# A change to a kernel

A Trainium2 kernel in Tile for eight cores. Each change is traced through the code before it is run; then its result is given, and at the end why.

## The inputs

From the reference program:

~~~python
kernel_name = 'mk_sandwich_d1_jaxref_r4_2397e0'
~~~

The reference program's inputs, by name, type and shape, before any split over the cores:

~~~text
L0_attn_h_t: bfloat16 [4, 2048, 512]
L0_attn_Wc: bfloat16 [512, 128]
L0_attn_bc: bfloat16 [128]
L0_attn_Wcq: bfloat16 [128, 512]
L0_attn_bcq: bfloat16 [512]
L0_attn_Wqr: bfloat16 [128, 256]
L0_attn_bqr: bfloat16 [256]
L0_attn_Wckv: bfloat16 [512, 128]
L0_attn_bckv: bfloat16 [128]
L0_attn_Wck: bfloat16 [128, 512]
L0_attn_bck: bfloat16 [512]
L0_attn_Wkr: bfloat16 [512, 256]
L0_attn_bkr: bfloat16 [256]
L0_attn_Wv: bfloat16 [128, 512]
L0_attn_bv: bfloat16 [512]
L0_attn_Wo: bfloat16 [512, 512]
L0_attn_bo: bfloat16 [512]
L0_ffn_gate_w: bfloat16 [64, 512]
L0_ffn_gate_up_proj: bfloat16 [64, 512, 384]
L0_ffn_down_proj: bfloat16 [64, 192, 512]
L0_ffn_shared_gate_w: bfloat16 [384, 512]
L0_ffn_shared_up_w: bfloat16 [384, 512]
L0_ffn_shared_down_w: bfloat16 [512, 384]
~~~

## The kernel

This version passes the check below. Parts that the changes do not touch are left out, as marked.

~~~python
import numpy as np
import ml_dtypes
import concourse.bass as bass
import concourse.tile as tile
from concourse import mybir
from concourse.libnrt import get_dma_mask_from_physical, logical_to_physical_core_id, PhysicalAddress
BF = mybir.dt.bfloat16
F32 = mybir.dt.float32
I32 = mybir.dt.int32
ALU = mybir.AluOpType
ACTF = mybir.ActivationFunctionType
AX = mybir.AxisListType
GROUPS = [list(range(8))]
BIG = 1e15
SCALER = 1.0 / float(np.sqrt(48.0))
P = 128
NT = 8
# ... lines 18 to 22 left out
    return {
        "L0_ffn_gate_up_proj": (c8, None, None),
        "L0_ffn_down_proj": (c8, None, None),
    }
def _consts():
    bf = ml_dtypes.bfloat16
    c = {}
    c["ident"] = np.eye(128)
    ind = np.zeros((128, 16, 4))
    for X in range(2):
# ... lines 33 to 49 stand in the diff
    c["slt"] = np.triu(np.ones((128, 128)), 1)
    c["iota"] = np.tile(np.arange(256.0), (128, 1))
    c["ones"] = np.ones((128, 128))
    seg = np.ones((128, 8, 64))
    seg[:, :, 0] = 0
    c["seg"] = seg.reshape(128, 512)
    seg16 = np.ones((128, 32, 16))
    seg16[:, :, 0] = 0
    c["seg16"] = seg16.reshape(128, 512)
    c["pcol"] = np.arange(128.0).reshape(128, 1)
    names, off, parts = {}, 0, []
    for k, v in c.items():
# ... lines 62 to 84 stand in the diff
    send = nc.dram_tensor("send", [8, 4, CAP, ROW], BF)
    send_rows = send[:, :, :, :].rearrange("s j q f -> (s j q) f")
    part4 = part[0:8192, :].rearrange("(r w p) f -> r w p f", r=8, p=P)
    oag = nc.dram_tensor("oag", [8, NT, P, 512], BF)
    from contextlib import ExitStack
    with ExitStack() as st:
        cp = st.enter_context(tc.tile_pool(name="const", bufs=1))
        wp = st.enter_context(tc.tile_pool(name="w", bufs=1))
        bp = st.enter_context(tc.tile_pool(name="big", bufs=1))
        sp = st.enter_context(tc.tile_pool(name="sm", bufs=4))
        tp = st.enter_context(tc.tile_pool(name="tmp", bufs=3))
        ep = st.enter_context(tc.tile_pool(name="exp", bufs=2))
        pst = st.enter_context(tc.tile_pool(name="pst", bufs=2, space=bass.MemoryType.PSUM))
        ps = st.enter_context(tc.tile_pool(name="ps", bufs=6, space=bass.MemoryType.PSUM))
        def bank(shape=None):
            return ps.tile(shape or [P, 512], F32, name="pm", tag="ps")
        pid = nc.sync.partition_id()
        x_sb = bp.tile([P, NT, 512], BF, name="x_sb", tag="A0")
        xnT = bp.tile([P, 4, 1024], BF, name="xnT", tag="A1")
        for w in range(0, NT, 2):
            nc.sync.dma_start(out=x_sb[:, w:w + 2, :], in_=x_in[:, bass.ds(pid * 8 + w, 2), :])
        call = cp.tile([P, cdata.shape[1]], BF, name="call")
        nc.scalar.dma_start(out=call[:, 0:128], in_=cdram[:, 0:128])
        scol = cp.tile([P, 4], F32, name="scol")
        nc.scalar.dma_start(out=scol[:], in_=sdram[:, :])
        C = {k: call[:, o:o + n] for k, (o, n) in cn.items()}
        ident = C["ident"]
        def load(name, shape, src, eng=nc.sync):
# ... lines 113 to 125 stand in the diff
        WQ = wp.tile([P, 16, 64], BF, name="WQ", tag="WQ")
# ... lines 127 to 151 stand in the diff
        sdw = bp.tile([P, 4, 384], BF, name="sdw")
        nc.sync.dma_start(out=sdw[:], in_=g["shared_down_w"].rearrange("(c p) n -> p c n", p=P))
        zt = bp.tile([P, ROW], BF, name="zt")
        nc.gpsimd.memset(zt[:], 0.0)
        def transpose4(dst, src, n=4, rows=P, eng=None):
            pt = pst.tile([P, 4, 128], BF, name="pt", tag="pt")
            for j in range(n):
                nc.tensor.transpose(pt[:, j, 0:rows], src[0:rows, j * 128:(j + 1) * 128], ident[0:rows, 0:rows])
            (eng or nc.vector.tensor_copy)(dst, pt[:, 0:n, 0:rows])
        def act_copy(o, i):
            nc.scalar.activation(o, i, ACTF.Copy)
        def rstd_of(src, mv, rs):
            st6 = sp.tile([P, 6], F32, name="st6")
            nc.vector.bn_stats(st6[:], src)
            nc.vector.bn_aggr(mv, st6[:])
            ve = sp.tile([P, 1], F32, name="ve")
            nc.vector.tensor_scalar(ve[:], mv[:, 1:2], EPS, None, ALU.add)
            nc.gpsimd.tensor_tensor(rs, ve[:], scol[:, 2:3], ALU.pow)
# ... lines 170 to 232 stand in the diff
            nc.sync.dma_start(out=GU[:, e:e + 2, :, :], in_=g["gate_up_proj"][e:e + 2].rearrange("e (k p) n -> p e k n", p=P))
            nc.sync.dma_start(out=DN[0:96, e:e + 2, :, :], in_=g["down_proj"][e:e + 2].rearrange("e (k p) n -> p e k n", p=96))
# ... lines 235 to 297 stand in the diff
                for gi in range(16):
                    gg = g0 + gi
                    for h in range(2):
                        rr = slice(64 * h, 64 * h + 64)
# ... lines 302 to 338 stand in the diff
            for k in range(4):
                nc.tensor.matmul(pm[:], oT[:, k, :], Wo[:, k, :], start=(k == 0), stop=False)
            nc.tensor.matmul(pm[:], C["e0"], bob[:], start=False, stop=True)
            sd[w] = [pm]
        def w_sq(w):
            pm = sd[w][0]
            ss = sp.tile([P, 1], F32, name="ss")
            jk = tp.tile([P, 512], BF, name="jk", tag="yn")
            nc.scalar.activation(jk[:], pm[:], ACTF.Square, accum_out=ss[:])
            rs = sp.tile([P, 1], F32, name="rsa")
            act_rstd(rs[:], ss[:], 1.0 / 512)
            sd[w] = [pm, rs]
# ... lines 351 to 360 stand in the diff
            act_rstd(rs[:], sd[w][0][:, 1:2], 1.0)
            sd[w].append(rs)
        def w_x2(w):
            mv, rs = sd[w]
            nc.vector.tensor_scalar(x2[:, w, :], x1[:, w, :], mv[:, 0:1], rs[:], ALU.subtract, ALU.mult)
        def w_t4b(w):
            pt = pst.tile([P, 4, 128], BF, name="pt", tag="pt")
            for j in range(4):
                nc.tensor.transpose(pt[:, j, :], x2[:, w, j * 128:(j + 1) * 128], ident)
            sd[w] = [pt]
        def w_ev(w):
            act_copy(x2T[:, :, w * P:(w + 1) * P], sd[w][0][:])
        def w_gate(w):
            pl = bank([P, 64])
            for k in range(4):
                nc.tensor.matmul(pl[:], x2T[:, k, w * P:(w + 1) * P], gwT[:, k, :], start=(k == 0), stop=(k == 3))
            sd[w] = [pl]
        def w_max(w):
            pl = sd[w][0]
            t8 = sp.tile([P, 8], F32, name="t8")
            nc.vector.max(t8[:], pl[:])
            nm = sp.tile([P, 1], F32, name="nm")
            nc.vector.tensor_scalar(nm[:], t8[:, 0:1], -1.0, None, ALU.mult)
            sd[w] = [pl, t8, nm]
        def w_ex(w):
            pl, t8, nm = sd[w]
            ex = sp.tile([P, 64], F32, name="ex")
            sm = sp.tile([P, 1], F32, name="smm")
            nc.scalar.activation(ex[:], pl[:], ACTF.Exp, bias=nm[:], accum_out=sm[:])
            sd[w] = [pl, t8, ex, sm]
        def w_sel(w):
            pl, t8, ex, sm = sd.pop(w)
            ri = sp.tile([P, 1], F32, name="ri")
            nc.vector.reciprocal(ri[:], sm[:])
            exn = sp.tile([P, 64], F32, name="exn")
            nc.vector.tensor_scalar(exn[:], ex[:], ri[:], 1e-30, ALU.mult, ALU.max)
            nc.vector.scalar_tensor_tensor(Wsel[:, :, w, :], pl[:].rearrange("p (a b) -> p a b", a=8), t8[:, 5:6],
                                           exn[:].rearrange("p (a b) -> p a b", a=8), ALU.is_ge, ALU.mult)
        gwT = wp.tile([P, 4, 64], BF, name="gwT")
        sguT = wp.tile([P, 4, 768], BF, name="sguT")
        sdT = wp.tile([P, 3, 512], BF, name="sdT")
        def prep(c):
            if c == 0:
                transpose4(gwT[:], gw[:], rows=64, eng=act_copy)
            elif c < 7:
# ... lines 406 to 458 stand in the diff
            for c in range(3):
                pgu = [bank(), bank()]
                for u in range(2):
                    for k in range(4):
                        nc.tensor.matmul(pgu[u][:], sguT[:, k, (u * 3 + c) * 128:(u * 3 + c) * 128 + 128], x2T[:, k, sl], start=(k == 0), stop=(k == 3))
                sgs = tp.tile([P, 512], BF, name="sgs", tag="xn")
                nc.scalar.activation(sgs[:], pgu[0][:], ACTF.Silu)
                ups = tp.tile([P, 512], BF, name="ups", tag="yn")
                act_copy(ups[:], pgu[1][:])
                mul(hsT[:, c, sl], ups[:], sgs[:], ALU.mult)
        Wr = bp.tile([P, 8, 64], BF, name="Wr")
        with tc.collective(replica_groups=GROUPS, shared_outs=[xag[:, :, :, :], Wr[:]], sems=2) as cc:
            tot = 0
            for w in range(NT):
# ... lines 473 to 478 left out
        Rm = wp.tile([P, 8, 192], BF, name="Rm", tag="WQ")
        oh8 = wp.tile([P, 8, 128], BF, name="oh8", tag="WK")
# ... lines 481 to 484 left out
        nc.vector.tensor_tensor_scan(cl[:].rearrange("p e t -> p (e t)"), C["seg"], Mc[:].rearrange("p e t -> p (e t)"), 0.0, ALU.mult, ALU.add)
        pp = bank()
        tot8 = bp.tile([P, 8], BF, name="tot8")
        nc.vector.tensor_copy(tot8[:], cl[:, :, 63])
        nc.tensor.matmul(pp[:, 0:8], C["slt"], tot8[:], start=True, stop=True)
# ... lines 490 to 494 left out
        nc.vector.tensor_tensor(cend[:], cpf[:], tot8[:], ALU.add)
        lt8 = wp.tile([P, 8, 128], BF, name="lt8", tag="Wo")
        iob = C["iota"][:, 0:128].unsqueeze(1).to_broadcast([P, 8, 128])
        nc.vector.tensor_tensor(lt8[:], iob, cend[:].unsqueeze(2).to_broadcast([P, 8, 128]), ALU.is_lt)
        nc.vector.tensor_tensor(oh8[:], iob, cprev[:].unsqueeze(2).to_broadcast([P, 8, 128]), ALU.is_ge)
        nc.vector.tensor_tensor(Rm[:, :, 0:64], cl[:], cprev[:].unsqueeze(2).to_broadcast([P, 8, 64]), ALU.add)
        pr = [bank([P, 4, 128]), bank([P, 4, 128])]
        pbase = pst.tile([P, 8], F32, name="pbase", tag="pt")
# ... lines 503 to 506 left out
        for e4 in range(2):
            e0 = 4 * e4
            nc.vector.tensor_tensor(oh8[:, e0:e0 + 4, :], oh8[:, e0:e0 + 4, :], lt8[:, e0:e0 + 4, :], ALU.mult)
            for e in range(e0, e0 + 4):
                nc.tensor.matmul(pr[e4][:, e - e0, :], oh8[:, e, :], Rm[:, e, 0:128], start=True, stop=True)
                nc.tensor.matmul(pbase[:, e:e + 1], oh8[:, e, :], C["pcol"], start=True, stop=True)
            nc.vector.tensor_scalar(cnt[:, e0:e0 + 4, :], pr[e4][:, :, 0:64], scol[:, 0:1], None, ALU.is_le)
            nc.vector.tensor_reduce(loc[:, e0:e0 + 4], cnt[:, e0:e0 + 4, :], AX.X, ALU.add)
            nc.vector.scalar_tensor_tensor(idx[:, e0:e0 + 4], loc[:, e0:e0 + 4], 128.0, pbase[:, e0:e0 + 4], ALU.mult, ALU.add)
        Xe = bp.tile([P, 8 * 512 + 8 * ROW], BF, name="Xe", tag="s2")
# ... lines 517 to 527 left out
        for e4 in range(2):
            e0 = 4 * e4
# ... lines 530 to 543 left out
        nc.tensor.matmul(pq2[:, 32:64], C["ones"], qt[:], start=True, stop=True)
# ... lines 545 to 566 left out
        nc.vector.tensor_scalar(ovm[:], q1[:], CAP + 0.5, 65536.0, ALU.is_gt, ALU.mult)
        q1m = bp.tile([P, 8], F32, name="q1m")
        nc.vector.tensor_scalar(q1m[:], q1[:], 1.0, -1.0, ALU.max, ALU.add)
        nc.vector.tensor_tensor(q1m[:], q1m[:], ovm[:], ALU.add)
        ridx = bp.tile([P, 8], I32, name="ridx")
        nc.vector.scalar_tensor_tensor(ridx[:], tt[:], float(CAP), q1m[:], ALU.mult, ALU.add)
        lidx = bp.tile([P, 8], F32, name="lidx")
        nc.vector.scalar_tensor_tensor(lidx[:], loc[:], 128.0, pbase[:, 0:8], ALU.mult, ALU.add)
        oidx = bp.tile([P, 8], I32, name="oidx")
        nc.vector.scalar_tensor_tensor(oidx[:], lidx[:], 65536.0, ovm[:], ALU.add, ALU.subtract)
        scs = []
        XT8 = bp.tile([P, 8, 4, 128], BF, name="XT8", tag="s1")
        exq = {}
        def ex_t(e):
            transpose4(XT8[:, e, :, :], Xg[:, e, :], eng=None if e % 2 else act_copy)
        def ex_up(e):
            ph = bank([P, 4, 128])
# ... lines 584 to 586 left out
            sg = ep.tile([96, 2, 128], BF, name="sg")
            nc.scalar.activation(sg[:], ph[0:96, 0:2, :], ACTF.Silu)
            exq[e] = (ph, sg)
        def ex_mul(e):
            ph, sg = exq[e]
            hd = ep.tile([96, 2, 128], BF, name="hd")
            nc.vector.tensor_tensor(hd[:], ph[0:96, 2:4, :], sg[:], ALU.mult)
            exq[e] = hd
        def ex_down(e):
            hd = exq.pop(e)
            pd = bank()
            for k in range(2):
                nc.tensor.matmul(pd[:], hd[:, k, :], DN[0:96, e, k, :], start=(k == 0), stop=(k == 1))
            nc.vector.tensor_scalar(eo[:, e, 0:512], pd[:], wgt[:, e:e + 1], None, ALU.mult)
            sc = nc.gpsimd.indirect_dma_start(out=send_rows, out_offset=bass.IndirectOffsetOnAxis(ap=ridx[:, e:e + 1], axis=0),
                                              in_=eo[:, e, :], in_offset=None, bounds_check=8 * 4 * CAP - 1, oob_is_err=False)
            for prev in scs:
                tc.declare_no_dep(sc.ins, prev.ins, reason="every routed row has a row of its own")
            scs.append(sc)
        with tc.manual_schedule(engines={mybir.EngineType.DVE, mybir.EngineType.PE, mybir.EngineType.Activation}):
# ... lines 607 to 619 left out
        def shared_down(w):
            pf[w] = bank()
# ... lines 622 to 624 left out
            shared_down(w)
        recv = bp.tile([P, 4, 4, ROW], BF, name="recv", tag="s3")
        with tc.collective(replica_groups=GROUPS, shared_outs=[recv[:]], sems=4) as cc:
            incs = [cc.remote_dma_broadcast_einops(recv[:, j, :, :], send[:, j, :, :].rearrange("s (k i) f -> s k i f", k=4), remote_sem=cc.sems[j],
                                                   rearrange="R S k i f -> S (R i) k f") for j in range(4)]
            for j in range(4):
                cc.wait_inc(cc.sems[j], incs[j], acquire=[recv[:, j, :, :]])
        xo = bp.tile([P, NT, 512], BF, name="xo", tag="s1")
        ohcs = {}
# ... lines 634 to 640 stand in the diff
        flr = bp.tile([P, 8, 2], BF, name="flr")
        g0 = bp.tile([P, 8, 512], BF, name="ga0", tag="A0")
        g1 = bp.tile([P, 8, 512], BF, name="ga1", tag="A1")
        g2 = wp.tile([P, 3, 8, 512], BF, name="ga2", tag="GU")
        g3 = wp.tile([P, 2, 8, 512], BF, name="ga3", tag="DN")
        g4 = bp.tile([P, 8, 512], BF, name="ga4", tag="s5")
        ga = [g0[:], g1[:], g2[:, 0], g2[:, 1], g2[:, 2], g3[:, 0], g3[:, 1], g4[:]]
        with tc.collective(replica_groups=GROUPS, shared_outs=[g0[:], g1[:], g2[:], g3[:], g4[:], flr[:]], sems=9) as cc:
            nf = cc.remote_dma_broadcast_einops(flr[:], fl[:], remote_sem=cc.sems[8], repeat="R p f -> S p R f")
            cc.wait_inc(cc.sems[8], nf, acquire=[flr[:]])
            with tc.manual_schedule(engines={mybir.EngineType.DVE, mybir.EngineType.PE, mybir.EngineType.Activation}):
                onehot(0)
                onehot(1)
                for j in range(4):
                    mv = sp.tile([P, 2, 2], F32, name="mv2")
                    rs = sp.tile([P, 2, 1], F32, name="rs2")
                    nmr = sp.tile([P, 2, 1], F32, name="nmr")
                    for t in range(2):
# ... lines 659 to 661 left out
                        for k in range(4):
                            nc.tensor.matmul(pf[w][:], ohcs[j][:, k, t * 128:t * 128 + 128], recv[:, j, k, 0:512], start=False, stop=(k == 3))
                        st6 = sp.tile([P, 6], F32, name="st6")
                        nc.vector.bn_stats(st6[:], pf[w][:])
                        nc.vector.bn_aggr(mv[:, t, :], st6[:])
                    if j < 2:
                        onehot(j + 2)
                    act_rstd(rs[:], mv[:, :, 1:2], 1.0)
                    nc.vector.scalar_tensor_tensor(nmr[:], mv[:, :, 0:1], -1.0, rs[:], ALU.mult, ALU.mult)
                    for t in range(2):
                        w = 2 * j + t
                        yn = tp.tile([P, 512], BF, name="yn", tag="yn")
                        nc.scalar.activation(yn[:], pf[w][:], ACTF.Identity, scale=rs[:, t, :], bias=nmr[:, t, :])
                        nc.vector.tensor_tensor(xo[:, w, :], yn[:], x1[:, w, :], ALU.add)
            for arm in tc.SwitchCoreId([mybir.EngineType.Pool, mybir.EngineType.SP], n=128):
                me = arm.logical % 8
                dst = logical_to_physical_core_id(arm.logical - me, arm.node_id_4, trn_type="TRN2")
                full = get_dma_mask_from_physical(int(arm) % 128, dst)
                pa = PhysicalAddress.from_phys(dst)
                srcs = [logical_to_physical_core_id(arm.logical - me + r, arm.node_id_4, trn_type="TRN2") for r in range(8)]
                total = sum(bin(get_dma_mask_from_physical(q, dst)).count("1") for q in srcs)
                for w in range(NT):
                    cc.remote_dma(ga[w][:, me, :], xo[:, w, :], remote_sem=cc.sems[w], pid=pa.pnc, routing_id=pa.rid, dma_engine_mask=full)
                if me == 0:
                    for w in range(NT):
# ... lines 687 to 689 left out
        nc.vector.tensor_reduce(anyf[:], flr[0:1, :, :].rearrange("p r t -> p (r t)"), AX.X, ALU.max)
        fv = nc.values_load(anyf[0:1, 0:1], min_val=0, max_val=1)
        with tc.If(fv != 0):
            rt = bp.tile([P, NT, 512], BF, name="rt", tag="sgu")
            for c in range(4):
                nc.gpsimd.dma_start(out=part[c * 2048:(c + 1) * 2048, :].rearrange("(p j) f -> p j f", p=P),
                                    in_=zt[:, 0:512].unsqueeze(1).to_broadcast([P, 16, 512]))
            for e in range(8):
                nc.gpsimd.indirect_dma_start(out=part_rows, out_offset=bass.IndirectOffsetOnAxis(ap=oidx[:, e:e + 1], axis=0),
                                             in_=eo[:, e, 0:512], in_offset=None, compute_op=ALU.add, bounds_check=8191, oob_is_err=False)
            with tc.collective(replica_groups=GROUPS, shared_outs=[rt[:]], shared_ins=[part_rows], sems=1) as cc:
                tot = 0
                for w in range(NT):
                    tot += cc.remote_dma_broadcast_einops(rt[:, w, :], part4[:, w, :, :], remote_sem=cc.sems[0], reduce="R S p f -> S p f", op=ALU.add)
                cc.wait_inc(cc.sems[0], tot, acquire=[rt[:]], acquire_for_writing=[part_rows])
            for w in range(NT):
# ... lines 706 to 712 left out
                st6 = sp.tile([P, 6], F32, name="st6")
                mv = sp.tile([P, 2], F32, name="mv")
                rs = sp.tile([P, 1], F32, name="rs")
# ... lines 716 to 728 left out
~~~

## The check

Each version is built for the chip and then run in the instruction-level simulator with its race detector on. The run must end, and the outputs must be finite and agree with the reference within bounds. A version can fail by a data race, a semaphore race, a deadlock, NaN or inf, wrong values, a read of memory that it has not written, or a refusal by the build. The simulator fills memory that was never written with NaN and refuses most reads of bytes that still belong to an earlier tile. Tile gives a tile its slot at its first write; tiles of one tag take their slots in the order in which the code first writes them, while other ready work may be reordered; a deadlock over slots is found when the kernel is built.

## Change 1, to the kernel above

~~~diff
--- before.py
+++ after.py
@@ -33,17 +33,6 @@
         for r in range(4):
             ind[64 * X + 48 + r, :, r] = 1
     c["ind"] = ind.reshape(128, 64)
-    sel = np.zeros((128, 16, 64))
-    for h in range(16):
-        for d in range(16):
-            sel[(h % 6) * 16 + d, h, 32 + d] = 1
-        for r in range(4):
-            for r2 in range(4):
-                if r2 != r:
-                    sel[97 + r, h, 48 + r2] = -BIG
-    c["sel"] = sel.reshape(128, 1024)
-    sel[96, :, 52] = 1
-    c["sel"] = sel.reshape(128, 1024)
     e0 = np.zeros((128, 128))
     e0[0] = 1
     c["e0"] = e0
@@ -62,23 +51,24 @@
         names[k] = (off, v.shape[1])
         off += v.shape[1]
         parts.append(v)
-    ax = np.zeros((32, 3, 1024))
-    ax[0] = 1
+    km = np.ones((5, 16, 4, 128))
     for r in range(4):
-        ax[1 + r] = (np.arange(1024) % 4) == r
-    return np.concatenate(parts, 1).astype(bf), names, ax.astype(bf)
+        for t in range(4):
+            km[r, :, t] = 0 if r == t else -BIG
+    return np.concatenate(parts, 1).astype(bf), names, km.reshape(5, 16, 512).astype(bf)
 def kernel(tc, ins, outs):
     nc = tc.nc
     out = outs[0][:, :, :]
     g = {k.replace("L0_attn_", "").replace("L0_ffn_", ""): v[tuple(slice(None) for _ in v.shape)] for k, v in ins.items()}
     x_in = g["h_t"].flatten_outer_dims().rearrange("(p T) f -> p T f", T=64)
-    cdata, cn, axd = _consts()
-    axdram = nc.inline_tensor(axd, name="caux")
+    cdata, cn, kmd = _consts()
+    kmdram = nc.inline_tensor(kmd, name="ckm")
     cdram = nc.inline_tensor(cdata, name="cpack")
     sdata = np.stack([np.arange(128.0), np.arange(128.0) + 1, np.full(128, -0.5), np.full(128, EPS)], 1).astype(np.float32)
     sdram = nc.inline_tensor(sdata, name="cscol")
     v_dram = nc.dram_tensor("v_dram", [1024, 512], BF)
-    o_dram = [nc.dram_tensor(f"o_dram{u}", [256, 512], BF) for u in range(4)]
+    kr_dram = nc.dram_tensor("kr_dram", [256, 1024], BF)
+    o_dram = [nc.dram_tensor(f"o_dram{u}", [128, 16, 4, 32], BF) for u in range(2)]
     xag = nc.dram_tensor("xag", [8, NT, P, 512], BF)
     part = nc.dram_tensor("part", [64 * P, 512], BF)
     part_rows = part[:, :]
@@ -113,13 +103,17 @@
             t = wp.tile(shape, BF, name=name, tag=name)
             eng.dma_start(out=t[:], in_=src)
             return t
+        Wkr = load("Wkr", [P, 4, 256], g["Wkr"].rearrange("(k p) n -> p k n", p=P), nc.scalar)
+        Wckv = load("Wckv", [P, 4, 128], g["Wckv"].rearrange("(k p) n -> p k n", p=P), nc.scalar)
         Wc = load("Wc", [P, 4, 128], g["Wc"].rearrange("(k p) n -> p k n", p=P), nc.scalar)
-        Wckv = load("Wckv", [P, 4, 128], g["Wckv"].rearrange("(k p) n -> p k n", p=P), nc.scalar)
-        Wkr = wp.tile([P, 4, 288], BF, name="Wkr", tag="Wkr")
-        nc.gpsimd.memset(Wkr[:, :, 256:288], 0.0)
-        nc.scalar.dma_start(out=Wkr[:, :, 0:256], in_=g["Wkr"].rearrange("(k p) n -> p k n", p=P))
-        nc.scalar.dma_start(out=call[:, 128:], in_=cdram[:, 128:])
         nc.scalar.preload_act_table_set("natural_log_exp_and_others")
+        bcol = wp.tile([P, 4], BF, name="bcol")
+        qkb = wp.tile([P, 2, 16], BF, name="qkb")
+        nc.gpsimd.memset(qkb[:], 0.0)
+        with nc.allow_non_contiguous_dma(reason="bias columns"):
+            nc.sync.dma_start(out=bcol[:, 0:1], in_=g["bc"].rearrange("(p o) -> p o", o=1))
+            nc.sync.dma_start(out=bcol[:, 1:2], in_=g["bckv"].rearrange("(p o) -> p o", o=1))
+            nc.sync.dma_start(out=bcol[:, 2:4], in_=g["bkr"].rearrange("(c p) -> p c", p=P))
         Wv = load("Wv", [P, 512], g["Wv"][:, :])
         bvb = wp.tile([P, 512], BF, name="bvb")
         nc.sync.dma_start(out=bvb[:], in_=g["bv"].rearrange("(o n) -> o n", o=1).to_broadcast([P, 512]))
@@ -127,25 +121,19 @@
         WK = wp.tile([P, 16, 64], BF, name="WK", tag="WK")
         nc.gpsimd.memset(WQ[:, :, 48:64], 0.0)
         nc.gpsimd.memset(WK[:, :, 32:64], 0.0)
+        nc.sync.dma_start(out=WK[:, :, 0:32], in_=g["Wck"].rearrange("p (h d) -> p h d", h=16))
         nc.sync.dma_start(out=WQ[:, :, 0:32], in_=g["Wcq"].rearrange("p (h d) -> p h d", h=16))
         nc.sync.dma_start(out=WQ[:, :, 32:48], in_=g["Wqr"].rearrange("p (h d) -> p h d", h=16))
-        nc.sync.dma_start(out=WK[:, :, 0:32], in_=g["Wck"].rearrange("p (h d) -> p h d", h=16))
-        SelA = C["sel"].rearrange("p (h d) -> p h d", h=16)
-        nc.sync.dma_start(out=SelA[96:97, :, 0:32], in_=g["bck"].rearrange("(o h d) -> o h d", o=1, h=16))
-        nc.sync.dma_start(out=SelA[96:97, :, 32:48], in_=g["bkr"].rearrange("(o h d) -> o h d", o=1, h=16))
-        qb = wp.tile([P, 16], BF, name="qb")
-        nc.gpsimd.memset(qb[:], 0.0)
-        bcol = wp.tile([P, 2], BF, name="bcol")
+        nc.sync.dma_start(out=call[:, 128:], in_=cdram[:, 128:])
         with nc.allow_non_contiguous_dma(reason="bias columns"):
-            nc.sync.dma_start(out=bcol[:, 0:1], in_=g["bc"].rearrange("(p o) -> p o", o=1))
-            nc.sync.dma_start(out=bcol[:, 1:2], in_=g["bckv"].rearrange("(p o) -> p o", o=1))
             for X in range(2):
-                nc.sync.dma_start(out=qb[64 * X:64 * X + 32, :], in_=g["bcq"].rearrange("(h d) -> d h", h=16))
-                nc.sync.dma_start(out=qb[64 * X + 32:64 * X + 48, :], in_=g["bqr"].rearrange("(h d) -> d h", h=16))
+                nc.sync.dma_start(out=qkb[64 * X:64 * X + 32, 1, :], in_=g["bck"].rearrange("(h d) -> d h", h=16))
+                nc.sync.dma_start(out=qkb[64 * X:64 * X + 32, 0, :], in_=g["bcq"].rearrange("(h d) -> d h", h=16))
+                nc.sync.dma_start(out=qkb[64 * X + 32:64 * X + 48, 0, :], in_=g["bqr"].rearrange("(h d) -> d h", h=16))
+        gw = load("gw", [64, 512], g["gate_w"][:, :])
         Wo = load("Wo", [P, 4, 512], g["Wo"].rearrange("(k p) n -> p k n", p=P))
         bos = wp.tile([1, 512], BF, name="bos")
         nc.sync.dma_start(out=bos[:], in_=g["bo"].rearrange("(o n) -> o n", o=1))
-        gw = load("gw", [64, 512], g["gate_w"][:, :])
         sgu = bp.tile([P, 6, 512], BF, name="sgu", tag="sgu")
         nc.sync.dma_start(out=sgu[:, 0:3, :], in_=g["shared_gate_w"].rearrange("(c p) n -> p c n", p=P))
         nc.sync.dma_start(out=sgu[:, 3:6, :], in_=g["shared_up_w"].rearrange("(c p) n -> p c n", p=P))
@@ -170,63 +158,114 @@
         def act_rstd(rs, var, scale):
             nc.scalar.activation(rs, var, ACTF.Ln, bias=scol[:, 3:4], scale=scale)
             nc.scalar.activation(rs, rs, ACTF.Exp, scale=-0.5)
-        mvs = [None] * NT
-        rss = [None] * NT
-        for w in range(NT + 1):
-            if w < NT:
-                mvs[w] = sp.tile([P, 2], F32, name="mv")
-                rss[w] = sp.tile([P, 1], F32, name="rs")
-                st6 = sp.tile([P, 6], F32, name="st6")
-                nc.vector.bn_stats(st6[:], x_sb[:, w, :])
-                nc.vector.bn_aggr(mvs[w][:], st6[:])
-                act_rstd(rss[w][:], mvs[w][:, 1:2], 1.0)
-            if w:
-                v = w - 1
-                xn = tp.tile([P, 512], BF, name="xn", tag="xn")
-                nc.vector.tensor_scalar(xn[:], x_sb[:, v, :], mvs[v][:, 0:1], rss[v][:], ALU.subtract, ALU.mult)
-                transpose4(xnT[:, :, v * P:(v + 1) * P], xn[:], eng=act_copy if v % 2 else None)
-        bcf = wp.tile([P, 2], F32, name="bcf")
-        nc.vector.tensor_copy(bcf[:], bcol[:])
+        lat = bp.tile([P, 4, 1024], BF, name="lat", tag="lat")
+        cqT, ckvT, krT = lat[:, 0, :], lat[:, 1, :], lat[:, 2:4, :]
+        V2 = bp.tile([P, 128, 33], BF, name="V2", tag="s5")
+        nc.gpsimd.memset(V2[:, :, 32:33], 1.0)
+        qT = bp.tile([P, 64, 128], BF, name="qT", tag="s1")
+        kT = bp.tile([P, 64, 128], BF, name="kT", tag="s2")
+        kbf = wp.tile([P, 16], F32, name="kbf")
+        bcf = wp.tile([P, 4], F32, name="bcf")
         QB = wp.tile([P, 16, 4], BF, name="QB")
-        nc.vector.tensor_tensor(QB[:], C["ind"].rearrange("p (h r) -> p h r", h=16), qb[:].unsqueeze(2).to_broadcast([P, 16, 4]), ALU.add)
-        lat = bp.tile([P, 5, 1024], BF, name="lat", tag="lat")
-        cqT, ckvT, krT = lat[:, 0, :], lat[:, 1, :], lat[:, 2:5, :]
-        nc.scalar.dma_start(out=krT[96:128, :, :], in_=axdram[:, :, :])
-        def latent(hh, which):
+        ln = {}
+        def ln_stat(w):
+            mv = sp.tile([P, 2], F32, name="mv")
+            rs = sp.tile([P, 1], F32, name="rs")
+            st6 = sp.tile([P, 6], F32, name="st6")
+            nc.vector.bn_stats(st6[:], x_sb[:, w, :])
+            nc.vector.bn_aggr(mv[:], st6[:])
+            act_rstd(rs[:], mv[:, 1:2], 1.0)
+            ln[w] = (mv, rs)
+        def ln_apply(w):
+            mv, rs = ln[w]
+            xn = tp.tile([P, 512], BF, name="xn", tag="xn")
+            nc.vector.tensor_scalar(xn[:], x_sb[:, w, :], mv[:, 0:1], rs[:], ALU.subtract, ALU.mult)
+            transpose4(xnT[:, :, w * P:(w + 1) * P], xn[:], eng=act_copy)
+        def latent(hh, which, on_act):
             sl = slice(hh * 512, hh * 512 + 512)
             pm = bank()
-            if which < 2:
-                W, M, c0 = (Wckv, Wc)[which], 128, 0
+            W, c0, dst, b = ((Wckv, 0, ckvT, 1), (Wc, 0, cqT, 0), (Wkr, 0, krT[:, 0, :], 2), (Wkr, 128, krT[:, 1, :], 3))[which]
+            for k in range(4):
+                nc.tensor.matmul(pm[:], W[:, k, c0:c0 + 128], xnT[:, k, sl], start=(k == 0), stop=(k == 3))
+            if on_act:
+                nc.scalar.activation(dst[:, sl], pm[:], ACTF.Identity, bias=bcf[:, b:b + 1])
             else:
-                W, M, c0 = Wkr, 96, 96 * (which - 2)
+                nc.vector.tensor_scalar(dst[:, sl], pm[:], bcf[:, b:b + 1], None, ALU.add)
+            if which >= 2:
+                nc.sync.dma_start(out=kr_dram[128 * (which - 2):128 * (which - 1), sl], in_=dst[:, sl])
+        def v_tile(w):
+            pm = bank()
+            on_act = w % 2 == 0
+            nc.tensor.matmul(pm[:], ckvT[:, w * P:(w + 1) * P], Wv[:], start=True, stop=not on_act)
+            vt = tp.tile([P, 512], BF, name="vt", tag="oT")
+            if on_act:
+                nc.tensor.matmul(pm[:], C["e0"], bvb[:], start=False, stop=True)
+                act_copy(vt[:], pm[:])
+            else:
+                nc.vector.tensor_tensor(vt[:], pm[:], bvb[:], ALU.add)
+            X, t = w // 4, w % 4
+            nc.sync.dma_start(out=v_dram[w * P:(w + 1) * P, :], in_=vt[:])
+            for h in range(2):
+                nc.sync.dma_start(out=V2[64 * h + t:64 * h + 64:4, 64 * X:64 * X + 64, 0:32],
+                                  in_=v_dram[w * P + 64 * h:w * P + 64 * h + 64, :].rearrange("g (j d) -> j g d", j=16))
+        def k_head(h):
+            pk = bank()
+            for X in range(2):
+                nc.tensor.matmul(pk[64 * X:64 * X + 64, :], WK[:, h, :], ckvT[:, X * 512:X * 512 + 512], start=True, stop=True)
+            nc.scalar.activation(kT[:, 4 * h:4 * h + 4, :], pk[:].rearrange("p (t g) -> p t g", t=4), ACTF.Identity, bias=kbf[:, h:h + 1])
+        def k_rows(c):
+            for X in range(2):
+                eng = (nc.sync, nc.gpsimd)[X]
+                eng.dma_start(out=kT[64 * X + 32:64 * X + 48, 32 * c:32 * c + 32, :].rearrange("p (h t) g -> p h (t g)", h=8),
+                              in_=kr_dram[128 * c:128 * c + 128, X * 512:X * 512 + 512].rearrange("(h d) t -> d h t", d=16))
+                eng.dma_start(out=kT[64 * X + 48:64 * X + 53, 32 * c:32 * c + 32, :],
+                              in_=kmdram[:, 8 * c:8 * c + 8, :].rearrange("p h (t g) -> p (h t) g", t=4))
+        def q_head(h):
+            pq = bank()
+            for X in range(2):
+                nc.tensor.matmul(pq[64 * X:64 * X + 64, :], WQ[:, h, :], cqT[:, X * 512:X * 512 + 512], start=True, stop=True)
+            nc.vector.tensor_tensor(qT[:, 4 * h:4 * h + 4, :], pq[:].rearrange("p (t g) -> p t g", t=4),
+                                    QB[:, h, :].unsqueeze(2).to_broadcast([P, 4, 128]), ALU.add)
+        wom = wp.tile([P, 4], F32, name="wom")
+        bom = wp.tile([1, 1], F32, name="bom")
+        bob = wp.tile([P, 512], BF, name="bob")
+        nc.gpsimd.memset(bob[:], 0.0)
+        def wo_mean():
+            nc.vector.tensor_reduce(wom[:], Wo[:], AX.X, ALU.add)
+            nc.vector.tensor_scalar(wom[:], wom[:], 1.0 / 512, None, ALU.mult)
             for k in range(4):
-                nc.tensor.matmul(pm[0:M, :], W[:, k, c0:c0 + M], xnT[:, k, sl], start=(k == 0), stop=(k == 3))
-            if which == 0:
-                nc.scalar.activation(ckvT[:, sl], pm[:], ACTF.Identity, bias=bcf[:, 1:2])
-            elif which == 1:
-                nc.scalar.activation(cqT[:, sl], pm[:], ACTF.Identity, bias=bcf[:, 0:1])
-            else:
-                nc.vector.tensor_copy(krT[0:96, which - 2, sl], pm[0:96, :])
-        V2 = bp.tile([P, 128, 33], BF, name="V2", tag="s5")
-        nc.gpsimd.memset(V2[:, :, 32:33], 1.0)
-        vsrc = v_dram[:, :].rearrange("(g t) (j d) -> (t j) g d", t=8, j=16)
-        for hh in range(2):
-            latent(hh, 0)
-            for w in range(4 * hh, 4 * hh + 4):
-                pm = bank()
-                on_act = w % 2 == 0
-                nc.tensor.matmul(pm[:], ckvT[:, w * P:(w + 1) * P], Wv[:], start=True, stop=not on_act)
-                vt = tp.tile([P, 512], BF, name="vt", tag="oT")
-                if on_act:
-                    nc.tensor.matmul(pm[:], C["e0"], bvb[:], start=False, stop=True)
-                    act_copy(vt[:], pm[:])
-                else:
-                    nc.vector.tensor_tensor(vt[:], pm[:], bvb[:], ALU.add)
-                nc.sync.dma_start(out=v_dram[w * P:(w + 1) * P, :], in_=vt[:])
-            nc.sync.dma_start(out=V2[:, hh * 64:hh * 64 + 64, 0:32], in_=vsrc[:, hh * 64:hh * 64 + 64, :])
-        for which in range(1, 5):
-            for hh in range(2):
-                latent(hh, which)
+                nc.vector.tensor_scalar(Wo[:, k, :], Wo[:, k, :], wom[:, k:k + 1], None, ALU.subtract)
+            nc.vector.tensor_reduce(bom[:], bos[:], AX.X, ALU.add)
+            nc.vector.tensor_scalar(bom[:], bom[:], 1.0 / 512, None, ALU.mult)
+            nc.vector.tensor_scalar(bob[0:1, :], bos[:], bom[:], None, ALU.subtract)
+        with tc.manual_schedule(engines={mybir.EngineType.DVE, mybir.EngineType.PE, mybir.EngineType.Activation}):
+            ln_stat(0)
+            ln_stat(1)
+            for w in range(8):
+                ln_apply(w)
+                if w + 2 < 8:
+                    ln_stat(w + 2)
+                if w == 3:
+                    nc.vector.tensor_copy(bcf[:], bcol[:])
+                if w >= 4 and w < 7:
+                    latent(0, (2, 3, 0)[w - 4], True)
+            for w in range(4):
+                v_tile(w)
+                latent(1, (2, 3, 0, 1)[w], w % 2 == 0)
+            latent(0, 1, True)
+            nc.vector.tensor_tensor(QB[:], C["ind"].rearrange("p (h r) -> p h r", h=16), qkb[:, 0, :].unsqueeze(2).to_broadcast([P, 16, 4]), ALU.add)
+            nc.vector.tensor_copy(kbf[:], qkb[:, 1, :])
+            for w in range(4, 8):
+                v_tile(w)
+            for h in range(17):
+                if h < 16:
+                    k_head(h)
+                if h:
+                    q_head(h - 1)
+                if h == 8:
+                    k_rows(0)
+            k_rows(1)
+            wo_mean()
         GU = wp.tile([P, 8, 4, 384], BF, name="GU", tag="GU")
         DN = wp.tile([P, 8, 2, 512], BF, name="DN", tag="DN")
         for e in range(0, 8, 2):
@@ -235,63 +274,35 @@
         zf = send_rows.rearrange("(c p q) f -> c p (q f)", c=2, p=P)
         for c in range(2):
             nc.sync.dma_start(out=zf[c].rearrange("p (a b) -> p a b", b=ROW), in_=zt[:].unsqueeze(1).to_broadcast([P, 8, ROW]))
-        qT = bp.tile([P, 512, 16], BF, name="qT", tag="s1")
-        kT = bp.tile([P, 512, 16], BF, name="kT", tag="s2")
-        for h in range(16):
-            pq = bank()
-            for X in range(2):
-                nc.tensor.matmul(pq[64 * X:64 * X + 64, :], WQ[:, h, :], cqT[:, X * 512:X * 512 + 512], start=True, stop=True)
-            nc.vector.tensor_tensor(qT[:, :, h].rearrange("p (a r) -> p a r", r=4), pq[:].rearrange("p (a r) -> p a r", r=4),
-                                    QB[:, h, :].unsqueeze(1).to_broadcast([P, 128, 4]), ALU.add)
-            pk = bank()
-            for X in range(2):
-                nc.tensor.matmul(pk[64 * X:64 * X + 64, :], WK[:, h, :], ckvT[:, X * 512:X * 512 + 512], start=True, stop=False)
-            for X in range(2):
-                nc.tensor.matmul(pk[64 * X:64 * X + 64, :], SelA[:, h, :], krT[:, h // 6, X * 512:X * 512 + 512], start=False, stop=True)
-            act_copy(kT[:, :, h], pk[:])
-        qf = qT[:].rearrange("p t h -> p (t h)")
-        kf = kT[:].rearrange("p t h -> p (t h)")
         Pt = bp.tile([P, 2, 64, 64], BF, name="Pt", tag="s3")
         O_sb = bp.tile([P, 2, 2, 32, 32], BF, name="O_sb", tag="s4")
         units = [(0, 0), (0, 1), (1, 0), (1, 1)]
-        mxs, mTs = [], []
-        for n in range(4):
-            mxs.append(bp.tile([P, 32], BF, name=f"mx{n}"))
-            mTs.append(bp.tile([32, 128], BF, name=f"mT{n}"))
-        def s_part(n, mid=None):
+        mxs = [bp.tile([P, 32], BF, name=f"mx{n}") for n in range(4)]
+        def score(pscr, lhs, rhs, n, gb):
             X, u = units[n]
             rows = slice(64 * X, 64 * X + 64)
-            for gb in range(4):
-                pscr = bank([P, 8, 64])
-                for gi in range(8):
-                    gg = u * 32 + gb * 8 + gi
-                    for h in range(2):
-                        b = (2 * gg + h) * 64
-                        nc.tensor.matmul(pscr[64 * h:64 * h + 64, gi, :], qf[rows, b:b + 64], kf[rows, b:b + 64], start=True, stop=True)
-                nc.vector.tensor_reduce(mxs[n][:, gb * 8:gb * 8 + 8], pscr[:], AX.X, ALU.max, negate=True)
-                if gb == 1 and mid is not None:
-                    s_fin(mid)
-        def s_fin(n):
+            for gi in range(8):
+                gg = u * 32 + gb * 8 + gi
+                for h in range(2):
+                    gr = 64 * h + gg
+                    nc.tensor.matmul(pscr[64 * h:64 * h + 64, gi, :], lhs[rows, :, gr], rhs[rows, :, gr], start=True, stop=True)
+        def s_gb(n, gb):
             X, u = units[n]
-            pt = pst.tile([P, 4, 128], BF, name="pt", tag="pt")
-            nc.tensor.transpose(pt[0:32, 0, :], mxs[n][:], ident)
-            nc.vector.tensor_copy(mTs[n][:], pt[0:32, 0, :])
-            r = 64 * X + 52
-            nc.sync.dma_start(out=qf[r:r + 1, u * 4096:(u + 1) * 4096].rearrange("o (g c) -> o g c", c=128), in_=mTs[n][:])
-        def sT_part(n):
+            pscr = bank([P, 8, 64])
+            score(pscr, qT, kT, n, gb)
+            nc.vector.tensor_reduce(mxs[n][:, gb * 8:gb * 8 + 8], pscr[:], AX.X, ALU.max, negate=True)
+            if gb == 3:
+                r = 64 * X + 52
+                for h in range(2):
+                    nc.sync.dma_start(out=qT[r:r + 1, :, 64 * h + 32 * u:64 * h + 32 * u + 32], in_=mxs[n][64 * h:64 * h + 64, :])
+        def sT_gb(n, gb):
             X, u = units[n]
-            rows = slice(64 * X, 64 * X + 64)
-            for gb in range(4):
-                pscr = bank([P, 8, 64])
-                for gi in range(8):
-                    gg = u * 32 + gb * 8 + gi
-                    for h in range(2):
-                        b = (2 * gg + h) * 64
-                        nc.tensor.matmul(pscr[64 * h:64 * h + 64, gi, :], kf[rows, b:b + 64], qf[rows, b:b + 64], start=True, stop=True)
-                g0 = u * 32 + gb * 8
-                nc.scalar.activation(Pt[:, X, g0:g0 + 8, :], pscr[:], ACTF.Exp, scale=SCALER)
-        oms = {}
-        def av_part(n):
+            pscr = bank([P, 8, 64])
+            score(pscr, kT, qT, n, gb)
+            g0 = u * 32 + gb * 8
+            nc.scalar.activation(Pt[:, X, g0:g0 + 8, :], pscr[:], ACTF.Exp, scale=SCALER)
+        om4 = [None, None]
+        def av(n):
             X, u = units[n]
             for g0 in (32 * u, 32 * u + 16):
                 pos = [bank(), bank()]
@@ -302,37 +313,32 @@
                         oo = 64 * (gi % 2)
                         c0 = (gi // 2) * 33
                         nc.tensor.matmul(pos[h][oo:oo + 64, c0:c0 + 33], Pt[rr, X, gg, :], V2[rr, X * 64 + gg, :], start=True, stop=True)
+                pvs = [pos[h][:, 0:264].rearrange("p (a b) -> p a b", b=33) for h in range(2)]
+                rcs = [sp.tile([P, 8, 1], F32, name="rc") for h in range(2)]
                 for h in range(2):
-                    pv = pos[h][:, 0:264].rearrange("p (a b) -> p a b", b=33)
-                    rc = sp.tile([P, 8, 1], F32, name="rc")
-                    nc.vector.reciprocal(rc[:], pv[:, :, 32:33])
-                    nc.vector.tensor_tensor(O_sb[:, X, h, g0 // 2:g0 // 2 + 8, :], pv[:, :, 0:32], rc[:].to_broadcast([P, 8, 32]), ALU.mult)
-            osink = o_dram[n][:, :].rearrange("(gg gp h t) (i d) -> gp (t i) h gg d", gg=16, gp=2, h=2, i=16)
+                    nc.vector.reciprocal(rcs[h][:], pvs[h][:, :, 32:33])
+                for h in range(2):
+                    nc.vector.tensor_tensor(O_sb[:, X, h, g0 // 2:g0 // 2 + 8, :], pvs[h][:, :, 0:32], rcs[h][:].to_broadcast([P, 8, 32]), ALU.mult)
+            od = o_dram[X][:, :, :, :].rearrange("(h a gp) i t d -> gp h (i t) a d", h=2, gp=2)
             for gp in range(2):
                 for h in range(2):
-                    nc.sync.dma_start(out=osink[gp, :, h], in_=O_sb[64 * gp:64 * gp + 64, X, h, 16 * u:16 * u + 16, :])
-            oms[n] = tp.tile([P, 2, 512], BF, name="om", tag="om")
-            nc.gpsimd.dma_start(out=oms[n][:], in_=o_dram[n][:, :].rearrange("(w p) f -> p w f", p=P))
-        wom = wp.tile([P, 4], F32, name="wom")
-        nc.vector.tensor_reduce(wom[:], Wo[:], AX.X, ALU.add)
-        nc.vector.tensor_scalar(wom[:], wom[:], 1.0 / 512, None, ALU.mult)
-        for k in range(4):
-            nc.vector.tensor_scalar(Wo[:, k, :], Wo[:, k, :], wom[:, k:k + 1], None, ALU.subtract)
-        bom = wp.tile([1, 1], F32, name="bom")
-        nc.vector.tensor_reduce(bom[:], bos[:], AX.X, ALU.add)
-        nc.vector.tensor_scalar(bom[:], bom[:], 1.0 / 512, None, ALU.mult)
-        bob = wp.tile([P, 512], BF, name="bob")
-        nc.gpsimd.memset(bob[:], 0.0)
-        nc.vector.tensor_scalar(bob[0:1, :], bos[:], bom[:], None, ALU.subtract)
+                    nc.sync.dma_start(out=od[gp, h, :, 16 * u:16 * u + 16, :], in_=O_sb[64 * gp:64 * gp + 64, X, h, 16 * u:16 * u + 16, :])
+            if u == 1:
+                om4[X] = ep.tile([P, 16, 4, 32], BF, name="om4", tag="om4")
+                nc.sync.dma_start(out=om4[X][:], in_=o_dram[X][:, :, :, :])
         x1 = bp.tile([P, NT, 512], BF, name="x1", tag="lat")
         x2 = bp.tile([P, NT, 512], BF, name="x2", tag="sgu")
         x2T = xnT
         Wsel = bp.tile([P, 8, NT, 8], BF, name="Wsel")
         sd = {}
         def w_t4(w):
+            X, t = w // 4, w % 4
+            pt = pst.tile([P, 4, 128], BF, name="pt", tag="pt")
+            for j in range(4):
+                nc.tensor.transpose(pt[:, j, :], om4[X][:, 4 * j:4 * j + 4, t, :], ident)
             oT = tp.tile([P, 4, 128], BF, name="oT", tag="oT")
+            act_copy(oT[:], pt[:])
             sd[w] = [oT]
-            transpose4(oT[:], oms[w // 2][:, w % 2, :])
         def w_wo(w):
             oT = sd[w][0]
             pm = bank()
@@ -351,10 +357,14 @@
         def w_x1(w):
             pm, rs = sd[w]
             nc.vector.scalar_tensor_tensor(x1[:, w, :], pm[:], rs[:], x_sb[:, w, :], ALU.mult, ALU.add)
+            sd[w] = []
+        def w_bn(w):
             st6 = sp.tile([P, 6], F32, name="st6")
             nc.vector.bn_stats(st6[:], x1[:, w, :])
+            sd[w] = [st6]
+        def w_ag(w):
             mv = sp.tile([P, 2], F32, name="mv")
-            nc.vector.bn_aggr(mv[:], st6[:])
+            nc.vector.bn_aggr(mv[:], sd[w][0][:])
             sd[w] = [mv]
         def w_ln3(w):
             rs = sp.tile([P, 1], F32, name="rsb")
@@ -406,53 +416,59 @@
                 transpose4(sguT[:, :, (c - 1) * 128:c * 128], sgu[:, c - 1, :], eng=act_copy)
             else:
                 transpose4(sdT[:, :, (c - 7) * 128:(c - 6) * 128], sdw[:, c - 7, :], n=3, eng=act_copy)
+        def w_step(i):
+            on = lambda w: 0 <= w < NT
+            if on(i):
+                w_wo(i)
+                w_sq(i)
+            if on(i - 1):
+                w_x1(i - 1)
+            if on(i - 2):
+                w_x2(i - 2)
+                w_t4b(i - 2)
+                w_ev(i - 2)
+                w_gate(i - 2)
+            if on(i - 1):
+                w_bn(i - 1)
+            if on(i - 3):
+                w_sel(i - 3)
+            if on(i - 1):
+                w_ag(i - 1)
+                w_ln3(i - 1)
+            if on(i - 2):
+                w_max(i - 2)
+                w_ex(i - 2)
+            if on(i + 1):
+                w_t4(i + 1)
         with tc.manual_schedule(engines={mybir.EngineType.DVE, mybir.EngineType.PE, mybir.EngineType.Activation}):
-            s_part(0)
-            for c in range(4):
-                prep(c)
-            s_part(1, 0)
-            for c in range(4, 7):
-                prep(c)
-            s_part(2, 1)
-            sT_part(0)
-            s_part(3, 2)
-            av_part(0)
-            sT_part(1)
-            s_fin(3)
-            sT_part(2)
-            av_part(1)
-            prep(7)
-            prep(8)
-            sT_part(3)
-            av_part(2)
-            prep(9)
-            prep(10)
-            av_part(3)
+            for gb in range(4):
+                s_gb(0, gb)
+                prep(gb)
+            for gb in range(4):
+                s_gb(1, gb)
+                prep(4 + gb)
+            for gb in range(4):
+                s_gb(2, gb)
+                sT_gb(0, gb)
+            for gb in range(4):
+                sT_gb(1, gb)
+            av(0)
+            s_gb(3, 0)
+            av(1)
+            for gb in range(1, 4):
+                s_gb(3, gb)
+                prep(7 + gb)
+            for gb in range(4):
+                sT_gb(2, gb)
+            av(2)
             w_t4(0)
-            for i in range(NT + 4):
-                on = lambda w: 0 <= w < NT
-                if on(i - 1):
-                    w_sq(i - 1)
-                if on(i - 2):
-                    w_x2(i - 2)
-                    w_t4b(i - 2)
-                if on(i - 3):
-                    w_sel(i - 3)
-                if on(i):
-                    w_wo(i)
-                if on(i - 2):
-                    w_ev(i - 2)
-                if on(i - 1):
-                    w_x1(i - 1)
-                if on(i - 2):
-                    w_gate(i - 2)
-                if on(i - 1):
-                    w_ln3(i - 1)
-                if on(i - 2):
-                    w_max(i - 2)
-                    w_ex(i - 2)
-                if on(i + 1):
-                    w_t4(i + 1)
+            w_step(0)
+            for gb in range(4):
+                sT_gb(3, gb)
+            w_step(1)
+            av(3)
+            for i in range(2, NT + 4):
+                w_step(i)
         hsT = bp.tile([P, 3, 1024], BF, name="hsT", tag="s4")
         def shared_up(hh, mul):
             sl = slice(hh * 512, hh * 512 + 512)
@@ -634,7 +650,7 @@
         def onehot(j):
             cf = sp.tile([P, 4], F32, name="cf")
             nc.vector.tensor_copy(cf[:], recv[:, j, :, 512])
-            ohcs[j] = tp.tile([P, 4, 256], BF, name="ohc", tag="om")
+            ohcs[j] = ep.tile([P, 4, 256], BF, name="ohc", tag="om4")
             for k in range(4):
                 nc.vector.tensor_scalar(ohcs[j][:, k, :], C["iota"], cf[:, k:k + 1], None, ALU.is_equal)
         outf = out.flatten_outer_dims().rearrange("(p r w) f -> p r w f", p=P, r=8)
~~~

### Trace

1. The diff in order.
 - `_consts`: `sel` removed; `ax` becomes `km` [5,16,512].
 - Setup: `axdram` becomes `kmdram`; `kr_dram` [256,1024] is new; `o_dram` is two [128,16,4,32] tensors.
 - Loads: `Wkr` is [P,4,256]; `bcol` is [P,4]; `qkb` replaces `qb`; `SelA` is gone; DMAs are reordered.
 - Front: layer norm, `latent`, `v_tile`, `k_head`, `k_rows`, `q_head`, `wo_mean` under a manual schedule. `qT`/`kT` become [P,64,128], and `lat` loses a plane.
 - Attention: `score`, `s_gb` and `sT_gb` use columns `gr`; the max row is a direct DMA; `om4` sits in `ep` (2 slots).
 - Back: `w_t4` reads `om4`; `w_x1` splits off `w_bn` and `w_ag`; `w_step` and a new order; `ohc` moves to tag `om4`.

2. Grouping of tokens. `pq[:].rearrange("p (t g) -> p t g", t=4)` makes the group in half X the tokens t*128+g, tile w = 4X+t, row g. Does a new set of four tokens change the result? `ind` puts 1 in q row 48+r at t=r; `km[r, :, t] = 0 if r == t else -BIG`. A query of t=2 meets row 50 of k, 0 at t=2 and -1e15 elsewhere. Attention runs over the 16 heads of one token, so the packing is free.

3. Who writes every row of `kT` before scores? `k_head` writes all 128 partitions: rows 0..31 the projection plus `kbf`, rows 32..63 zero (`WK[:, :, 32:64]` memset, `qkb` memset). `k_rows(c)` then covers rows 32..47 and 48..52 in both halves. For c=0 it fills heads 0..7 (blocks 0..31), emitted at h=8 after `k_head(7)`; for c=1, blocks 32..63 after h=15. The DMA sizes are [16,8,512] on both sides and [5,32,128] on both sides. Source `kr_dram` rows 128c..128c+127 hold eight heads of 16. Its writers are `latent` calls (0,2),(0,3),(1,2),(1,3), all before `k_rows`. Covered.

4. `qT` row 52 must be finite in the first pass. `WQ[:, :, 48:64]` is zero, and `QB` at row 52 is `ind` 0 plus `qkb` 0. It is 0 while k row 52 is 1 (`km[4]`), so the first pass adds nothing. Rows 53..63 are zero on both sides.

5. The max row. In `s_gb` the output partition is 64h+q, column gb*8+gi. The DMA writes `qT[r:r+1, :, 64 * h + 32 * u:...+32]` from `mxs[n][64 * h:64 * h + 64, :]`: 64 x 32 elements, q outer, gg inner on both sides. For n=3, X=1, u=1, h=1: r=116, columns 96..127, matching gr = 64+32+gb*8+gi. `sT_gb(n, ·)` comes after `s_gb(n, 3)` for n=0,1,2,3, so Tile orders score read, DMA, second read. The transpose formerly used is not needed, since DMA crosses partitions.

6. V. `V2[64 * h + t:64 * h + 64:4, ...]` is 16 partitions 64h+t+4j; the source is [16,64,32] as j, g, d. For w=6: X=1, t=2, columns 64..127. `Pt` partition is k index 4j+t in row block h, and `av` reads `V2[rr, X * 64 + gg, :]`. The indices agree. The partition stride sits in dim 0 of the DMA pattern, the only place the Trainium skill (DMA: Bandwidth & Descriptors) says a DMA takes partitions from. Eight w's times two h's fill everything; column 32 is the memset.

7. Output of attention. O_sb partition is 64*(gg%2)+4i+t, index a = gg//2. `(h a gp) i t d` gives g = 64h+2a+gp, so it lands in the right place; i and t merge at strides 128 and 32. `om4[X]` loads at u=1, after u=0 of that X is written (av(0), av(2)). `w_t4` for w=5 takes X=1, t=1, columns (4 heads x 32) = features 128j..128j+127, matching `Wo` chunk j. Its input is a [128,4,32] pattern of 128 elements per partition, strided in the free dimension, which is legal as an operand; whether the builder demands a two-dimensional shape is not printed.

8. Order of the front. `ln_apply` 0..3 fill xnT columns 0..511 before `latent(0, 2)` at w=4; `bcf` is copied at w=3. `v_tile(0)` reads ckvT from `latent(0, 0)` at w=6; `v_tile(4)` reads half 1, written by `latent(1, 0)` at w=2 of the next loop. `q_head` needs `latent(1, 1)` and `latent(0, 1)`, both issued. `QB` and `kbf` come before the heads.

9. Can in-order DVE, PE and ACT deadlock over slots? It is enough that a slot is freed earlier in program order than its next first write. `ps` has 6: in `w_step(i)` live banks are pm(i-1), pl(i-3), pm(i); `w_x1(i - 1)` frees one, `w_gate(i - 2)` takes one, `w_sel(i - 3)` frees one: three at most. Between steps 0 and 1, pm(0) is held while `sT_gb(3)` cycles single banks; in `av(3)` pm(1) plus two pairs is 5. `pst` has 2: each `pt` is evacuated before the next but one. In `sp`, four slots: `mv` holds at most two in `ln_stat`, one later; `rc` two per round. `oT` (3): vt is finished, then oT(i+1) while oT(i) is consumed. No cycle.

10. `sd` chain. Step i=4: w_x1(3) leaves [], w_x2(2) uses [mv, rs] from step 3, w_t4b and w_gate replace it, w_bn(3) and w_ag(3) give [mv], w_ln3(3) appends. w_sel(1) pops the four from step 3. `w_t4(4)` first occurs in w_step(3), after `av(3)`. `prep` runs 0..7 and 8..10; gwT precedes w_gate, and sgu is fully read before x2 takes its slot.

11. `ohc` in two slots: onehot(0), onehot(1), then onehot(2) follows j=0's matmuls on `ohcs[0]`, onehot(3) those of j=1. Two suffice on the printed lines; 659 to 661 are left out.

12. PSUM rules. The Trainium skill (PSUM) says different row tiles may not write one bank at once. In `score` X fixes the row tile for a whole bank; in `av` each h has its own `pos[h]`. The s_gb(2)/sT_gb(0) interleave uses different banks. DVE and ACT touching one pm are ordered by Tile.

13. Space: `om4` costs 8 KiB for the old 6 KiB; `sel` returns 2 KiB, `lat` 2 KiB, mT 1 KiB. A net shrink.

14. `wo_mean` reads `bos` and `Wo` and writes row 0 of the memset `bob`; the loads and the memset are emitted before, and `w_wo` follows.

15. Weighing: no fault is found. The riskiest access is the direct write of the max row into `qT` among score reads, closed by the `gr` column match and emission before `sT_gb`. Residual risk lies in builder checks on the three-dimensional transpose input and strided-partition DMAs. A pass is the forecast.

Verdict before the run: it passes the check (chance of passing: 79 in 100).

### Result

The version was refused by the build.

~~~text
AssertionError: matmul: the stationary operand (lhsT) lowers to [[2048, 128], [128, 4], [1, 32]], which must be a [K, M] pattern with exactly one free dimension (got 3 dims including the partition dim); slice or rearrange lhsT so its free dims merge (the compiler back end: "RHS AP can only have one free dimension")
~~~

## Why change 1 failed

Another version passed the same check. Against the failing version:

~~~diff
--- before.py
+++ after.py
@@ -324,8 +324,9 @@
                 for h in range(2):
                     nc.sync.dma_start(out=od[gp, h, :, 16 * u:16 * u + 16, :], in_=O_sb[64 * gp:64 * gp + 64, X, h, 16 * u:16 * u + 16, :])
             if u == 1:
-                om4[X] = ep.tile([P, 16, 4, 32], BF, name="om4", tag="om4")
-                nc.sync.dma_start(out=om4[X][:], in_=o_dram[X][:, :, :, :])
+                om4[X] = ep.tile([P, 4, 512], BF, name="om4", tag="om4")
+                for t in range(4):
+                    nc.sync.dma_start(out=om4[X][:, t, :].rearrange("p (i d) -> p i d", i=16), in_=o_dram[X][:, :, t, :])
         x1 = bp.tile([P, NT, 512], BF, name="x1", tag="lat")
         x2 = bp.tile([P, NT, 512], BF, name="x2", tag="sgu")
         x2T = xnT
@@ -333,11 +334,8 @@
         sd = {}
         def w_t4(w):
             X, t = w // 4, w % 4
-            pt = pst.tile([P, 4, 128], BF, name="pt", tag="pt")
-            for j in range(4):
-                nc.tensor.transpose(pt[:, j, :], om4[X][:, 4 * j:4 * j + 4, t, :], ident)
             oT = tp.tile([P, 4, 128], BF, name="oT", tag="oT")
-            act_copy(oT[:], pt[:])
+            transpose4(oT[:], om4[X][:, t, :], eng=act_copy)
             sd[w] = [oT]
         def w_wo(w):
             oT = sd[w][0]
~~~

The fault is the operand of the transpose in `w_t4`: `nc.tensor.transpose(pt[:, j, :], om4[X][:, 4 * j:4 * j + 4, t, :], ident)`. The data tile is passed as the matmul's stationary operand.

The tile is `om4[X] = ep.tile([P, 16, 4, 32], BF, ...)`, so one partition holds 16 * 4 * 32 = 2048 elements. The slice keeps 4 heads at step 4 * 32 = 128 and 32 elements at step 1. That gives `[[2048, 128], [128, 4], [1, 32]]`, the pattern in the message. The two free dimensions could merge only if the head step equalled the run length, and 128 is not 32. The deciding rule is in the message: lhsT must be "a [K, M] pattern with exactly one free dimension".

Both hunks of the repair bear on it. The first makes the tile `[P, 4, 512]` and fills it with one DMA per `t`, so the reordering from (i, t, d) to (t, i, d) happens in the copy. The second passes `om4[X][:, t, :]` to `transpose4`, which cuts contiguous `src[0:rows, j * 128:(j + 1) * 128]`: 128 elements at step 1. The refused operand is gone, so this is a cure and does not merely quiet the check.

On a chip. The build refuses this version, so no program exists and nothing reaches a chip.

The trace in hindsight. Step 7 went wrong. It named the right operand, "a [128,4,32] pattern of 128 elements per partition, strided in the free dimension, which is legal as an operand", and assumed that legality without a rule. It then left open "whether the builder demands a two-dimensional shape", and step 15 kept that only as residual risk.

The printed tile shape gives the steps 128 and 1 at once, so the dimensions visibly do not merge. The earlier version took `oms[w // 2][:, w % 2, :]` through `transpose4`, which cuts contiguous 128-element slices: the change left that form. The Trainium skill (TensorE: Matmul & The Clock Gate) says a transpose is a matmul with the data as one operand; it does not state the one-free-dimension rule.

In step 9, "three at most" is right: after `w_wo(i)`, pm(i-1), pm(i) and pl(i-3) are three, and after `w_x1` frees pm(i-1), `w_gate` brings it to three again, so the count holds.

To carry over. When a change moves a tile's layout and slices it for `nc.tensor.transpose` or a matmul's lhsT, write out the slice's step and count pairs and check that the free dimensions merge into one. Element count per partition alone does not show it.
